# Scheduling of the output stores in the last layer-norm stage: first-half stores go through a short queue on the sync engine

A Trainium2 kernel in raw Bass for eight cores, reviewed for correctness before it was run.

## The reference

~~~python
import numpy as np
import jax
import jax.numpy as jnp
def _softmax(x, axis=-1):
    return jax.nn.softmax(x, axis=axis)
def _gelu(x):
    return jax.nn.gelu(x, approximate=True)
def _silu(x):
    return jax.nn.silu(x)
def _sigmoid(x):
    return jax.nn.sigmoid(x)
def _layernorm(x, axis=-1, eps=1e-5):
    m = jnp.mean(x, axis=axis, keepdims=True)
    v = jnp.var(x, axis=axis, keepdims=True)
    return (x - m) / jnp.sqrt(v + eps)
def _scatter_add(tgt, idx, src, axis=0):
    return tgt.at[idx].add(src)
def _segment_sum(src, seg, n):
    return jax.ops.segment_sum(src, seg, n)
kernel_name = 'mk_seq_postln_d1_jaxref_1024_c2f0b5'
def setup_inputs(seed: int = 0):
    np.random.seed(seed)
    _w = jnp.asarray
    def _L0_attn_setup():
        import jax, jax.numpy as jnp
        import numpy as np
        import math
        D = 1024
        key = jax.random.key(seed)
        ks = jax.random.split(key, 5)
        B, S = (4, 2048)
        scale = 1.0 / math.sqrt(D)
        x = jax.random.normal(ks[0], (B, S, D), dtype=jnp.float32)
        W_qkv = jax.random.normal(ks[1], (D, 3 * D), dtype=jnp.float32) * scale
        b_qkv = jax.random.normal(ks[2], (3 * D,), dtype=jnp.float32) * 0.01
        W_out = jax.random.normal(ks[3], (D, D), dtype=jnp.float32) * scale
        b_out = jax.random.normal(ks[4], (D,), dtype=jnp.float32) * 0.01
        return {'x': x, 'W_qkv': W_qkv, 'b_qkv': b_qkv, 'W_out': W_out, 'b_out': b_out}
    _L0_attn_in = _L0_attn_setup()
    def _L0_ffn_setup():
        import jax, jax.numpy as jnp
        import numpy as np
        DM, NE, ES, ESZ = (1024, 16, 4, 64)
        BATCH, SEQ = (8, 2048)
        key = jax.random.key(seed)
        k = jax.random.split(key, 5)
        scale = 0.02
        return {'x': jax.random.normal(k[0], (BATCH, SEQ, DM), dtype=jnp.float32), 'controller': jax.random.normal(k[1], (DM, NE, ES), dtype=jnp.float32) * scale, 'f1': jax.random.normal(k[2], (DM, NE, ES, ESZ), dtype=jnp.float32) * scale, 'f2': jax.random.normal(k[3], (NE, ES, ESZ, DM), dtype=jnp.float32) * scale, 'bias': jax.random.normal(k[4], (NE, ES, ESZ), dtype=jnp.float32) * scale}
    _L0_ffn_in = _L0_ffn_setup()
    _d = {
        "L0_attn_x": _L0_attn_in["x"],
        "L0_attn_W_qkv": _L0_attn_in["W_qkv"],
        "L0_attn_b_qkv": _L0_attn_in["b_qkv"],
        "L0_attn_W_out": _L0_attn_in["W_out"],
        "L0_attn_b_out": _L0_attn_in["b_out"],
        "L0_ffn_controller": _L0_ffn_in["controller"],
        "L0_ffn_f1": _L0_ffn_in["f1"],
        "L0_ffn_f2": _L0_ffn_in["f2"],
        "L0_ffn_bias": _L0_ffn_in["bias"],
    }
    _x0 = _d["L0_attn_x"]
    _d["L0_attn_x"] = jax.random.normal(jax.random.fold_in(jax.random.key(seed), 1), (8, 4096, 1024), dtype=_x0.dtype)
    del _x0
    return _d
def reference(L0_attn_x, L0_attn_W_qkv, L0_attn_b_qkv, L0_attn_W_out, L0_attn_b_out, L0_ffn_controller, L0_ffn_f1, L0_ffn_f2, L0_ffn_bias):
    def _L0_attn_ref(x, W_qkv, b_qkv, W_out, b_out):
        import jax, jax.numpy as jnp
        import numpy as np
        import math
        D = 1024
        qkv = x @ W_qkv + b_qkv
        q, k, v = jnp.split(qkv, 3, axis=-1)
        inv_sqrt_d = 1.0 / math.sqrt(D)
        scores = jnp.einsum('bqd,bkd->bqk', q, k) * inv_sqrt_d
        attn = jax.nn.softmax(scores, axis=-1)
        ctx = jnp.einsum('bqk,bkd->bqd', attn, v)
        return ctx @ W_out + b_out
    def _L0_ffn_ref(x, controller, f1, f2, bias):
        import jax, jax.numpy as jnp
        import numpy as np
        DM, NE, ES, ESZ = (1024, 16, 4, 64)
        BATCH, SEQ = (8, 2048)
        ne = controller.shape[1]
        d = x.shape[-1]
        grouped = x.reshape(x.shape[:-2] + (-1, ne, d))
        logits = jnp.einsum('...btd,des->...btes', grouped, controller)
        tie = jnp.linspace(0.0, 1e-06, ne, dtype=logits.dtype).reshape(ne, 1, 1)
        logits = logits + tie
        perm = (logits == jnp.max(logits, axis=-3, keepdims=True)).astype(x.dtype)
        sel = jnp.einsum('...btd,...btes->...besd', grouped, perm)
        inner = jax.nn.relu(jnp.einsum('...besd,desf->...besf', sel, f1) + bias)
        inter = jnp.einsum('...besf,esfd->...besd', inner, f2)
        out = jnp.einsum('...besd,...btes->...btd', inter, perm)
        return out.reshape(x.shape)
    x = L0_attn_x
    x = _layernorm(x + _L0_attn_ref(x, L0_attn_W_qkv, L0_attn_b_qkv, L0_attn_W_out, L0_attn_b_out), axis=-1)
    x = _layernorm(x + _L0_ffn_ref(x, L0_ffn_controller, L0_ffn_f1, L0_ffn_f2, L0_ffn_bias), axis=-1)
    return x
~~~

## The kernel before

This version passed the check below.

~~~python
import numpy as np
import ml_dtypes
from contextlib import ExitStack
import concourse.bass as bass
import concourse.mybir as mybir
from concourse.bass_utils import run_bass_kernel_spmd
F32 = mybir.dt.float32
BF16 = mybir.dt.bfloat16
AF = mybir.ActivationFunctionType
ALU = mybir.AluOpType
AX = mybir.AxisListType
S = 4096
D = 1024
NC = 8
ES = 64
FW = 64
G = S // 16
NT = S // 128
NH = 2 * NT
SCALE = 1.0 / 32.0
class Line:
    def __init__(self, sem):
        self.sem = sem
        self.n = 0
        self.ops = []
        self.passed = {}
    def wait(self, *tokens):
        for t in tokens:
            if t is not None and t[1] > self.passed.get(t[0], 0):
                self.passed[t[0]] = t[1]
                self.ops.append(("wait", t[0], t[1]))
    def do(self, fn):
        self.ops.append(("do", fn, None))
    def mark(self, fn):
        self.n += 1
        self.ops.append(("mark", fn, self.sem))
        return (self.sem, self.n)
def build_nc():
    nc = bass.Bass("TRN2", target_bir_lowering=False)
    def din(name, shape, dt=F32):
        return nc.dram_tensor(name, shape, dt, kind="ExternalInput").ap()
    x_d = din("x", [S, D])
    xt_d = din("xt", [D, S])
    wqt_d = din("wqt", [D, D])
    wkt_d = din("wkt", [D, D])
    wvt_d = din("wvt", [D, D])
    wo_d = din("wo", [D, D])
    bcol_d = din("bcol", [128, 24])
    bout_d = din("bout_t", [128, D])
    ctrl_d = din("ctrl", [128, NC * 128])
    f1_d = din("f1", [32 * 128, 1024])
    f2_d = din("f2", [ES * FW, D])
    fbias_d = din("fbias_t", [128, 32])
    tie_d = din("tie", [128, 136])
    glmask_d = din("glmask", [128, 8])
    ident_d = din("ident", [128, 128], BF16)
    y_d = nc.dram_tensor("y", [S, D], F32, kind="ExternalOutput").ap()
    hsp_d = nc.dram_tensor("hsp", [S, D], BF16, kind="Internal").ap()
    f1b_d = nc.dram_tensor("f1b", [32 * 128, 1024], BF16, kind="Internal").ap()
    f2b_d = nc.dram_tensor("f2b", [ES * FW, D], BF16, kind="Internal").ap()
    stack = ExitStack()
    def sb(name, shape, dt):
        return stack.enter_context(nc.sbuf_tensor(name, shape, dt))
    A = sb("arenaA", [128, 32768], BF16)
    B = sb("xT", [128, 32768], BF16)
    V = sb("vw", [128, 32768], BF16)
    WC = sb("wcrow", [128, 1024], F32)
    PC = sb("permC", [128, S], BF16)
    CB = sb("ctrlb", [128, NC * 128], BF16)
    IDT = sb("identb", [128, 128], BF16)
    FBT = sb("fbias", [128, 32], F32)
    GLM = sb("glm", [128, 8], F32)
    BC = sb("bcols", [128, 24], F32)
    BCB = sb("bcolsb", [128, 24], BF16)
    UB = sb("ubias", [128, 8], F32)
    SM = sb("small", [128, 64], F32)
    BN = sb("bnbuf", [128, 160], F32)
    PS = stack.enter_context(nc.psum_tensor("ps", [128, 4096], F32))
    def bank(i):
        return PS[:, i * 512:(i + 1) * 512]
    WV, WO, W2, AM = 0, 8192, 16384, 24576
    QP, P, PT, XR, HB, HT, RT = 0, 4096, 6144, 10240, 16384, 18432, 20480
    XRF = A[:, XR:XR + 6144].bitcast(F32)
    LGF = A[:, RT:RT + 544].bitcast(F32)
    LG = LGF[:, 0:128]
    TIE = LGF[:, 128:256]
    PEN = LGF[:, 256:264]
    GMX = LGF[:, 264:272]
    SCR = A[:, RT + 544:RT + 1568]
    PTM = A[:, 22528:24576]
    WQ, WK, STG = 0, 8192, 16384
    STF = V[:, STG:STG + 16384].bitcast(F32)
    CO = PC[:, 0:2048].bitcast(F32)
    EPS = SM[:, 0:1]
    T, VE, C, GP, SP = Line("sT"), Line("sV"), Line("sC"), Line("sG"), Line("sS")
    chans = {}
    def dma(q, chan, dst, src, **kw):
        chans[chan] = chans.get(chan, 0) + 16
        q.ops.append(("dma", lambda e, d=dst, s=src, k=kw: e.dma_start(d, s, **k), chan))
        return (chan, chans[chan])
    def mm(out, lhsT, rhs, first, last, mark=False, **kw):
        fn = lambda e, o=out, l=lhsT, r=rhs, a=first, z=last, k=kw: e.matmul(o, l, r, start=a, stop=z, **k)
        if mark:
            return T.mark(fn)
        T.do(fn)
    def tpose(out, src, ident):
        return T.mark(lambda e, o=out, s=src, i=ident: e.transpose(o, s, i))
    def act(out, src, func, **kw):
        return C.mark(lambda e, o=out, s=src, f=func, k=kw: e.activation(o, s, f, **k))
    def ve(method, *a, **kw):
        return VE.mark(lambda e, m=method, a=a, k=kw: m(e, *a, **k))
    copy = lambda e, *a, **k: e.tensor_copy(*a, **k)
    tt = lambda e, *a, **k: e.tensor_tensor(*a, **k)
    ts = lambda e, *a, **k: e.tensor_scalar(*a, **k)
    stt = lambda e, *a, **k: e.scalar_tensor_tensor(*a, **k)
    rmax = lambda e, *a, **k: e.reduce_max(*a, **k)
    recip = lambda e, *a, **k: e.reciprocal(*a, **k)
    bns = lambda e, *a, **k: e.bn_stats(*a, **k)
    bna = lambda e, *a, **k: e.bn_aggr(*a, **k)
    mset = lambda e, *a, **k: e.memset(*a, **k)
    d_bc = dma(C, "bc", BC[:], bcol_d)
    d_id = dma(C, "id", IDT[:], ident_d)
    d_bo = dma(C, "bo", WC[:], bout_d)
    d_fb = dma(C, "fb", FBT[:], fbias_d)
    d_gl = dma(C, "gl", GLM[:], glmask_d)
    d_cb = dma(GP, "cb", CB[:], ctrl_d)
    t_eps = ve(mset, EPS, 1e-5)
    VE.wait(d_bc)
    t_bcb = ve(copy, BCB[:], BC[:])
    feeds = []
    for d in range(NC):
        feeds.append((wkt_d[d * 128:(d + 1) * 128, :], V[:, WK + d * 1024:WK + (d + 1) * 1024]))
        feeds.append((wqt_d[d * 128:(d + 1) * 128, :], V[:, WQ + d * 1024:WQ + (d + 1) * 1024]))
    for d in range(NC):
        feeds.append((wvt_d[d * 128:(d + 1) * 128, :], A[:, WV + d * 1024:WV + (d + 1) * 1024]))
        feeds.append((wo_d[d * 128:(d + 1) * 128, :], A[:, WO + d * 1024:WO + (d + 1) * 1024]))
    for b in range(4):
        for c in range(NC):
            feeds.append((xt_d[c * 128:(c + 1) * 128, b * 1024:(b + 1) * 1024],
                          B[:, c * S + b * 1024:c * S + (b + 1) * 1024]))
    fed = [None] * len(feeds)
    def feed(j):
        src, dst = feeds[j]
        slot = STF[:, (j % 8) * 1024:(j % 8 + 1) * 1024]
        if j >= 8:
            SP.wait(fed[j - 8])
        landed = dma(SP, "st%d" % (j % 8), slot, src)
        if j % 2 == 0:
            VE.wait(landed)
            fed[j] = ve(copy, dst, slot)
        else:
            C.wait(landed)
            fed[j] = act(dst, slot, AF.Identity)
    bank_free = [None] * 8
    def product(dst, left, right, first_feed, part):
        for d in range(NC):
            T.wait(fed[first_feed + 2 * d], fed[first_feed + 2 * d + 1])
            for r in range(4):
                for h in range(2):
                    bk = r * 2 + h
                    if d == 0:
                        T.wait(bank_free[bk])
                    row = part * 4 + r
                    done = mm(bank(bk), left(d)[:, row * 128:(row + 1) * 128],
                              right(d)[:, h * 512:(h + 1) * 512], d == 0, d == NC - 1, mark=True)
                    if d == NC - 1:
                        out = A[:, dst + row * 1024 + h * 512:dst + row * 1024 + (h + 1) * 512]
                        yield bk, done, out
    def evacuate(triples):
        toks = []
        for n, (bk, done, out) in enumerate(triples):
            if n % 2 == 0:
                VE.wait(done)
                bank_free[bk] = ve(copy, out, bank(bk))
            else:
                C.wait(done)
                bank_free[bk] = act(out, bank(bk), AF.Identity)
            toks.append(bank_free[bk])
        return toks
    wk = lambda d: V[:, WK + d * 1024:WK + (d + 1) * 1024]
    wq = lambda d: V[:, WQ + d * 1024:WQ + (d + 1) * 1024]
    wv = lambda d: A[:, WV + d * 1024:WV + (d + 1) * 1024]
    wo = lambda d: A[:, WO + d * 1024:WO + (d + 1) * 1024]
    for j in range(16):
        feed(j)
    am_done = evacuate(list(product(AM, wq, wk, 0, 0)))
    for j in range(16, 24):
        feed(j)
    am_done += evacuate(list(product(AM, wq, wk, 0, 1)))
    for j in range(24, 32):
        feed(j)
    T.wait(t_bcb, bank_free[0], bank_free[1], bank_free[2])
    for m in range(NC):
        for d in range(NC):
            t_u = mm(bank(0)[:, m:m + 1], wk(d)[:, m * 128:(m + 1) * 128], BCB[:, d:d + 1],
                     d == 0, d == NC - 1, mark=(d == NC - 1))
    for h in range(2):
        for d in range(NC):
            t_wc = mm(bank(1 + h), BCB[:, 8 + d:9 + d].broadcast_to([128, 128]),
                      wq(d)[:, h * 512:(h + 1) * 512], d == 0, d == NC - 1, mark=(d == NC - 1))
    T.wait(bank_free[3], bank_free[4], fed[17], fed[19], fed[21], fed[23], fed[25], fed[27], fed[29], fed[31])
    for h in range(2):
        for d in range(NC):
            t_co = mm(bank(3 + h), BCB[:, 16 + d:17 + d].broadcast_to([128, 128]),
                      wo(d)[:, h * 512:(h + 1) * 512], d == 0, d == NC - 1, mark=(d == NC - 1))
    VE.wait(t_u)
    t_ub = ve(copy, UB[:], bank(0)[:, 0:8])
    VE.wait(t_co, d_bo)
    t_co2 = ve(tt, CO, PS[:, 3 * 512:5 * 512], WC[:], ALU.add)
    VE.wait(t_wc, t_co2)
    t_wcs = ve(copy, WC[:], PS[:, 512:3 * 512])
    bank_free[0], bank_free[1], bank_free[2] = t_ub, t_wcs, t_wcs
    bank_free[3], bank_free[4] = t_co2, t_co2
    w2_done = evacuate(list(product(W2, wv, wo, 16, 0)))
    for j in range(32, 40):
        feed(j)
    w2_done += evacuate(list(product(W2, wv, wo, 16, 1)))
    for j in range(40, 48):
        feed(j)
    T.wait(*w2_done)
    for t in range(NT):
        if t % 8 == 0:
            b = t // 8
            T.wait(*[fed[32 + b * 8 + c] for c in range(NC)])
            if b in (1, 2):
                for j in range(40 + b * 8, 48 + b * 8):
                    feed(j)
        if t == 16:
            VE.wait(*fed)
        for h in range(2):
            bk = (t * 2 + h) % 8
            T.wait(bank_free[bk])
            for c in range(NC):
                done = mm(bank(bk), B[:, c * S + t * 128:c * S + (t + 1) * 128],
                          A[:, W2 + c * 1024 + h * 512:W2 + c * 1024 + (h + 1) * 512],
                          c == 0, c == NC - 1, mark=(c == NC - 1))
            VE.wait(done)
            bank_free[bk] = ve(tt, V[:, t * 1024 + h * 512:t * 1024 + (h + 1) * 512],
                               bank(bk), CO[:, h * 512:(h + 1) * 512], ALU.add)
    v_done = t_co_used = bank_free[7]
    v_T = done
    cast_tok = [None, None]
    casts = [0]
    def cast_piece(n):
        if n < 32:
            cast_tok[0] = dma(GP, "fc1", f1b_d[n * 128:(n + 1) * 128, :], f1_d[n * 128:(n + 1) * 128, :])
        else:
            m = n - 32
            cast_tok[1] = dma(GP, "fc2", f2b_d[m * 128:(m + 1) * 128, :], f2_d[m * 128:(m + 1) * 128, :])
    XV = lambda i: XRF[:, (i % 3) * 1024:(i % 3 + 1) * 1024]
    HV = lambda i: A[:, HB + (i % 2) * 1024:HB + (i % 2 + 1) * 1024]
    HTV = lambda i: A[:, HT + (i % 2) * 1024:HT + (i % 2 + 1) * 1024]
    def sm(i, k, n=1):
        o = 4 + (i % 2) * 28 + k
        return SM[:, o:o + n]
    x_land = [None] * NT
    xr_free = [None] * NT
    c_tok = [None] * NT
    mx_tok = {}
    nb_tok = {}
    ex_tok = {}
    pt_tok = {}
    ct_tok = {}
    fac_tok = [None] * NT
    w_tok = [None] * NT
    m1_tok = [None] * NT
    m2_tok = [None] * NT
    agg_tok = [None] * NT
    rs_tok = [None] * NT
    h_tok = [None] * NT
    ht_tok = [None] * NT
    hst_tok = [None] * NT
    lgm_tok = [None] * NT
    lg_tok = [None] * NT
    prm_tok = [None] * NT
    ptr_tok = [None] * NT
    ptm_tok = [None] * NT
    d_tie = [None]
    def load_x(i):
        if i < NT:
            SP.wait(xr_free[i - 3] if i >= 3 else v_T)
            x_land[i] = dma(SP, "xr%d" % (i % 3), XV(i), x_d[i * 128:(i + 1) * 128, :])
    q_done = [None]
    def q_block(b):
        for m in range(NC):
            bk = m % 4
            T.wait(bank_free[bk])
            for c in range(NC):
                done = mm(bank(bk), A[:, AM + c * 1024 + m * 128:AM + c * 1024 + (m + 1) * 128],
                          B[:, c * S + b * 512:c * S + (b + 1) * 512], c == 0, c == NC - 1, mark=(c == NC - 1))
            q_done[0] = done
            C.wait(done)
            bank_free[bk] = act(A[:, QP + m * 512:QP + (m + 1) * 512], bank(bk), AF.Identity, bias=UB[:, m:m + 1])
        return bank_free[3]
    def scores(n):
        i, h = n // 2, n % 2
        for kb in range(4):
            T.wait(bank_free[kb])
            for c in range(NC):
                done = mm(bank(kb), A[:, QP + c * 512 + (i % 4) * 128:QP + c * 512 + (i % 4 + 1) * 128],
                          B[:, c * S + h * 2048 + kb * 512:c * S + h * 2048 + (kb + 1) * 512],
                          c == 0, c == NC - 1, mark=(c == NC - 1))
            mx_tok[n, kb] = done
    def maximum(n, kb):
        VE.wait(mx_tok[n, kb])
        mx_tok[n, kb] = ve(rmax, sm(n // 2, kb), bank(kb), AX.X)
    def row_const(i):
        VE.wait(x_land[i], t_wcs, c_tok[i - 1] if i >= 1 else None)
        c_tok[i] = ve(stt, SCR, XV(i), 1.0, WC[:], ALU.mult, ALU.mult, accum_out=sm(i, 5))
    def half_bias(n):
        i, h = n // 2, n % 2
        VE.wait(mx_tok[n, 3], ex_tok.get((n - 1, 1)))
        t = ve(rmax, sm(i, 4), sm(i, 0, 4), AX.X)
        VE.wait(t)
        t = ve(tt, sm(i, 6 + h), sm(i, 4), sm(i, 5), ALU.add)
        VE.wait(t)
        nb_tok[n] = ve(ts, sm(i, 8), sm(i, 6 + h), sm(i, 5), -SCALE, ALU.subtract, ALU.mult)
    def exponent(n):
        i, h = n // 2, n % 2
        C.wait(nb_tok[n])
        for p in range(2):
            C.wait(pt_tok.get((n - 1, p)))
            ex_tok[n, p] = act(A[:, P + p * 1024:P + (p + 1) * 1024], PS[:, p * 1024:(p + 1) * 1024], AF.Exp,
                               bias=sm(i, 8), scale=SCALE, accum_out=sm(i, 10 + 2 * h + p))
            bank_free[2 * p] = bank_free[2 * p + 1] = ex_tok[n, p]
    def turn(n):
        for p in range(2):
            SP.wait(ex_tok[n, p], ct_tok.get(n - 2))
            dst = A[:, PT + (n % 2) * 2048 + p * 1024:PT + (n % 2) * 2048 + (p + 1) * 1024].rearrange(
                "p (c r) -> p c r", c=8)
            pt_tok[n, p] = dma(SP, "pt%d" % ((n % 2) * 2 + p), dst, A[:, P + p * 1024:P + (p + 1) * 1024],
                               transpose=True)
    def context(n):
        i, h = n // 2, n % 2
        for kt in range(16):
            if kt % 8 == 0:
                T.wait(pt_tok[n, kt // 8])
            for v in range(2):
                bk = 4 + 2 * h + v
                if kt == 0:
                    T.wait(bank_free[bk])
                done = mm(bank(bk), A[:, PT + (n % 2) * 2048 + kt * 128:PT + (n % 2) * 2048 + (kt + 1) * 128],
                          V[:, (h * 16 + kt) * 1024 + v * 512:(h * 16 + kt) * 1024 + (v + 1) * 512],
                          kt == 0, kt == 15, mark=(kt == 15))
        ct_tok[n] = done
    def weights_of(i):
        VE.wait(nb_tok[2 * i], nb_tok[2 * i + 1])
        t = ve(tt, sm(i, 14), sm(i, 6), sm(i, 7), ALU.max)
        VE.wait(t)
        t = ve(ts, sm(i, 15), sm(i, 14), -SCALE, None, ALU.mult)
        C.wait(t)
        t = act(sm(i, 16, 2), sm(i, 6, 2), AF.Exp, bias=sm(i, 15), scale=SCALE)
        VE.wait(t, ex_tok[2 * i + 1, 1])
        t = ve(tt, sm(i, 18, 2), sm(i, 10, 4).rearrange("p (h t) -> p h t", t=2)[:, :, 0],
               sm(i, 10, 4).rearrange("p (h t) -> p h t", t=2)[:, :, 1], ALU.add)
        VE.wait(t)
        t = ve(tt, sm(i, 18, 2), sm(i, 18, 2), sm(i, 16, 2), ALU.mult)
        VE.wait(t)
        t = ve(tt, sm(i, 20), sm(i, 18), sm(i, 19), ALU.add)
        VE.wait(t)
        t = ve(recip, sm(i, 21), sm(i, 20))
        VE.wait(t)
        w_tok[i] = ve(ts, sm(i, 22, 2), sm(i, 16, 2), sm(i, 21), None, ALU.mult)
    def merge1(i):
        VE.wait(ct_tok[2 * i], w_tok[i], x_land[i])
        m1_tok[i] = ve(stt, XV(i), PS[:, 4 * 512:6 * 512], sm(i, 22), XV(i), ALU.mult, ALU.add)
        bank_free[4] = bank_free[5] = m1_tok[i]
    def merge2(i):
        VE.wait(ct_tok[2 * i + 1], m1_tok[i])
        m2_tok[i] = ve(stt, XV(i), PS[:, 6 * 512:8 * 512], sm(i, 23), XV(i), ALU.mult, ALU.add)
        bank_free[6] = bank_free[7] = m2_tok[i]
    def stats(i):
        VE.wait(m2_tok[i])
        o = (i % 2) * 16
        ve(bns, BN[:, o:o + 6], XV(i)[:, 0:512])
        t = ve(bns, BN[:, o + 6:o + 12], XV(i)[:, 512:1024])
        VE.wait(t)
        agg_tok[i] = ve(bna, BN[:, o + 12:o + 14], BN[:, o:o + 12])
    def rstd(i):
        o = (i % 2) * 16
        C.wait(agg_tok[i], t_eps)
        t = act(BN[:, o + 14:o + 15], BN[:, o + 13:o + 14], AF.Ln, bias=EPS)
        C.wait(t)
        rs_tok[i] = act(BN[:, o + 14:o + 15], BN[:, o + 14:o + 15], AF.Exp, scale=-0.5)
    def normal(i):
        o = (i % 2) * 16
        VE.wait(rs_tok[i], hst_tok[i - 2] if i >= 2 else None, ht_tok[i - 2] if i >= 2 else None)
        h_tok[i] = ve(ts, HV(i), XV(i), BN[:, o + 12:o + 13], BN[:, o + 14:o + 15], ALU.subtract, ALU.mult)
        xr_free[i] = h_tok[i]
    def store_h(i):
        GP.wait(h_tok[i])
        hst_tok[i] = dma(GP, "h%d" % (i % 2), hsp_d[i * 128:(i + 1) * 128, :], HV(i))
        SP.wait(h_tok[i], lgm_tok[i - 2] if i >= 2 else None)
        ht_tok[i] = dma(SP, "ht%d" % (i % 2), HTV(i).rearrange("p (c r) -> p c r", c=8), HV(i), transpose=True)
    def chosen_bank(i):
        return (3, 3) if i == NT - 1 else (6, 4)
    def logits(i):
        bk = chosen_bank(i)[0]
        T.wait(ht_tok[i], bank_free[bk], d_cb)
        for c in range(NC):
            done = mm(bank(bk)[:, 0:128], CB[:, c * 128:(c + 1) * 128], HTV(i)[:, c * 128:(c + 1) * 128],
                      c == 0, c == NC - 1, mark=(c == NC - 1))
        lgm_tok[i] = done
    def choose(i):
        bk = chosen_bank(i)[0]
        VE.wait(lgm_tok[i], d_tie[0])
        t = ve(tt, LG, bank(bk)[:, 0:128], TIE, ALU.add)
        bank_free[bk] = t
        VE.wait(t)
        l3 = LG.rearrange("p (g t) -> p g t", t=16)
        t = ve(rmax, GMX, l3, AX.X)
        VE.wait(t)
        t = ve(tt, GMX, GMX, PEN, ALU.add)
        VE.wait(t, t_co_used)
        prm_tok[i] = ve(tt, PC[:, i * 128:(i + 1) * 128].rearrange("p (g t) -> p g t", t=16), l3,
                        GMX.unsqueeze(2).broadcast_to([128, 8, 16]), ALU.is_equal)
    def turn_perm(i):
        bk = chosen_bank(i)[1]
        T.wait(prm_tok[i], bank_free[bk], d_id)
        ptr_tok[i] = tpose(bank(bk)[:, 0:64].bitcast(BF16), PC[:, i * 128:(i + 1) * 128], IDT[:])
    def keep_perm(i):
        VE.wait(ptr_tok[i])
        bk = chosen_bank(i)[1]
        v = bank(bk)[:, 0:64].bitcast(BF16).rearrange("p (q g e) -> p q e g", q=2, g=2)
        ptm_tok[i] = ve(rmax, PTM[:, i * 64:(i + 1) * 64].rearrange("p (q e) -> p q e", q=2), v, AX.X)
        bank_free[bk] = ptm_tok[i]
    SEL, INN, PB, F1S = 0, 8192, (24576, 16384), 28672
    INP, YS = (0, 16384), 24576
    YF = A[:, YS:YS + 8192].bitcast(F32)
    ST, MV, RS, SH = 32, 128, 144, 152
    hl_tok = {}
    pb_tok = {}
    g_tok = {}
    sel_tok = {}
    f1_ld = [None] * 32
    f1_tok = {}
    f2_ld = []
    in_tok = {}
    s_tok = {}
    inp_tok = {}
    sw_tok = [None] * 16
    co_tok = [None] * 64
    hr_ld = [None] * 64
    st_tok = [None] * 64
    ag_tok = [None] * NT
    ln2_tok = [None] * 8
    sh_tok = [None] * 8
    po_tok = [None] * 64
    y_dma = [None] * 64
    am_free = [None]
    def load_h(k, lo, hi, half):
        SP.wait(mx_tok[NH - 1, 3], pt_tok[NH - 1, 0], pt_tok[NH - 1, 1], *[hst_tok[t] for t in range(lo, hi)])
        cols = slice(half * 512, half * 512 + 512)
        tok = dma(SP, "hl%d" % (k + 10 * half),
                  B[:, lo * 1024:hi * 1024].rearrange("p (t d) -> p t d", d=1024)[:, :, cols],
                  hsp_d[lo * 128:hi * 128, :].rearrange("(t p) d -> p t d", p=128)[:, :, cols])
        for t in range(lo, hi):
            hl_tok[t, half] = tok
    h_parts = [(g, 4 * g, 4 * g + 4) for g in range(7)] + [(7, 28, 30), (8, 30, 31), (9, 31, 32)]
    def choices(ec, b):
        GP.wait(*[ptm_tok[t] for t in range(b * 8, b * 8 + 8)])
        GP.wait(d_gl, am_free[0])
        if ec == 1:
            GP.wait(hst_tok[NT - 1], hst_tok[NT - 2], ht_tok[NT - 1], ht_tok[NT - 2], lgm_tok[NT - 1])
        if ec >= 2:
            GP.wait(g_tok[(ec - 2) * 8 + 7, 2 * b + 1])
        o = PB[ec % 2] + b * 1024
        dst = A[:, o:o + 1024].rearrange("p (t g e i) -> p t g e i", t=8, g=2, e=16)
        src = PTM[:, b * 512:(b + 1) * 512].rearrange("p (t e) -> p t e", t=8)[:, :, ec * 16:(ec + 1) * 16]
        for g in range(2):
            pb_tok[ec, b] = GP.mark(lambda e, d=dst[:, :, g], s=src, g=g: e.tensor_tensor(
                d, s.unsqueeze(3).broadcast_to([128, 8, 16, 4]),
                GLM[:, g * 4:(g + 1) * 4].unsqueeze(1).unsqueeze(1).broadcast_to([128, 8, 16, 4]), ALU.mult))
    def gather(u, b, q):
        ec, c = u // 8, u % 8
        bk = b % 4 if u >= 3 or b >= 6 else b % 3
        T.wait(bank_free[bk], pb_tok[ec, b // 2])
        for k in range(4):
            t = b * 4 + k
            T.wait(hl_tok[t, c // 4])
            o = PB[ec % 2] + t * 128
            done = mm(bank(bk)[:, k * 128:(k + 1) * 128],
                      B[:, t * 1024 + c * 128:t * 1024 + (c + 1) * 128], A[:, o:o + 128],
                      k == 0, k == 3, mark=(k == 3))
        g_tok[u, b] = done
        src = bank(bk).rearrange("p (t x i) -> p x t i", t=4, i=4)
        o = SEL + (u % 2) * 4096
        dst = A[:, o:o + 4096].rearrange("p (x b t i) -> p x b t i", x=32, b=8, i=4)[:, :, b]
        q.wait(done, f1_tok.get((u - 2, b >= 6)))
        if q is C:
            tok = act(dst, src, AF.Identity)
        else:
            tok = ve(copy, dst, src)
        bank_free[bk] = tok
        sel_tok[u, b] = tok
    def load_f1(u):
        SP.wait(am_free[0], cast_tok[0], f1_tok.get((u - 4, True)))
        o = F1S + (u % 4) * 1024
        f1_ld[u] = dma(SP, "f1%d" % (u % 4), A[:, o:o + 1024], f1b_d[u * 128:(u + 1) * 128, :])
    def product1(u, parts=(0, 1)):
        ec, c = u // 8, u % 8
        lo, hi = (0 if 0 in parts else 96), (128 if 1 in parts else 96)
        T.wait(f1_ld[u], *[sel_tok[u, b] for b in range(lo // 16, hi // 16)])
        o = F1S + (u % 4) * 1024
        sel = A[:, SEL + (u % 2) * 4096:SEL + (u % 2 + 1) * 4096].rearrange("p (g e n) -> p g e n", g=2, e=16)
        for pl in range(8):
            if c == 0 and pl % 2 == 0:
                T.wait(bank_free[4 + pl // 2])
            out = PS[:, 2048 + pl * 256:2048 + (pl + 1) * 256].rearrange("p (g n) -> p g n", g=2)
            for r in range(2):
                pos = 4 * (pl // 2) + 2 * r + pl % 2
                done = mm(out[64 * r:64 * r + 64, :, lo:hi], A[:, o + (pl * 2 + r) * 64:o + (pl * 2 + r + 1) * 64],
                          sel[:, :, pos, lo:hi], c == 0 and pl % 2 == 0 and lo == 0, c == 7 and pl % 2 == 1,
                          mark=(pl == 7 and r == 1))
        for k in parts:
            f1_tok[u, k == 1] = done
    def rectify(ec):
        for pl in range(8):
            pr = ec * 8 + pl
            q = C if (pl // 2) % 2 == 0 else VE
            q.wait(f1_tok[ec * 8 + 7, True], d_fb)
            src = PS[:, 2048 + pl * 256:2048 + (pl + 1) * 256].rearrange("p (g b i) -> p g b i", g=2, b=4)
            dst = A[:, INN + pr * 256:INN + (pr + 1) * 256].rearrange("p (b g i) -> p g b i", g=2, b=4)
            if q is C:
                tok = act(dst, src, AF.Relu, bias=FBT[:, pr:pr + 1])
            else:
                tok = ve(ts, dst, src, FBT[:, pr:pr + 1], 0.0, ALU.add, ALU.max)
            in_tok[pr] = tok
            bank_free[4 + pl // 2] = tok
    def load_f2(k):
        SP.wait(ct_tok[NH - 1], cast_tok[1])
        f2_ld.append(dma(SP, "f2%d" % k, V[:, k * 4096:(k + 1) * 4096].rearrange("p (r d) -> p r d", d=1024),
                         f2b_d[k * 512:(k + 1) * 512, :].rearrange("(r p) d -> p r d", p=128)))
    def unit(j, k, q):
        b, dq, b0 = j // 4, j % 4, (k % 2) * 2
        T.wait(bank_free[b0], bank_free[b0 + 1])
        for m in range(2):
            for h in range(2):
                for r in range(2):
                    pr = h * 16 + 2 * k + m
                    T.wait(f2_ld[pr // 4], in_tok[pr])
                    lo, hi = 64 * r, 64 * r + 64
                    done = mm(PS[64 * h:64 * h + 64, (b0 + r) * 512 + m * 256:(b0 + r) * 512 + (m + 1) * 256],
                              A[lo:hi, INN + pr * 256 + b * 64:INN + pr * 256 + (b + 1) * 64],
                              V[lo:hi, pr * 1024 + dq * 256:pr * 1024 + (dq + 1) * 256],
                              m == 0, m == 1, mark=(m == 1 and h == 1 and r == 1))
        src = PS[:, b0 * 512:b0 * 512 + 1024].rearrange("p (e d w) -> p d e w", e=4, w=2)
        o = INP[j % 2]
        dst = A[:, o:o + 8192].rearrange("p (d e w) -> p d e w", e=32, w=2)[:, :, 4 * k:4 * k + 4]
        q.wait(done, sw_tok[j - 2] if j >= 2 else None, f1_tok[31, True], g_tok[31, 7])
        if q is C:
            tok = act(dst, src, AF.Identity)
        else:
            tok = ve(copy, dst, src)
        bank_free[b0] = bank_free[b0 + 1] = tok
        inp_tok[j, k] = tok
    def swap(j):
        VE.wait(*[inp_tok[j, k] for k in range(8)])
        VE.wait(g_tok[31, 7], co_tok[(j // 2 - 2) * 8 + 7] if j >= 4 else None)
        o, half = INP[j % 2], j // 2 % 2
        src = A[:, o:o + 8192].bitcast(F32).rearrange("p (d g w) -> p d g w", g=16, w=2)
        dst = B[:, half * 16384:(half + 1) * 16384].bitcast(F32).rearrange("p (g d w) -> p d g w", g=16, w=2)
        sw_tok[j] = ve(lambda e, *a: e.transpose(*a), dst[:, (j % 2) * 128:(j % 2 + 1) * 128], src)
    def place(m):
        s, i = m // 8, m % 8
        return s // 2, i, s % 2, s // 2 * 8 + i
    def hrv(m):
        return CB[:, (m % 2) * 512:(m % 2 + 1) * 512]
    def load_hr(m):
        b, i, half, t = place(m)
        SP.wait(lgm_tok[NT - 1], co_tok[m - 2] if m >= 2 else None)
        hr_ld[m] = dma(SP, "hr%d" % (m % 2), hrv(m), hsp_d[t * 128:(t + 1) * 128, half * 512:(half + 1) * 512])
    def combine(m):
        b, i, half, t = place(m)
        bk = 4 + m % 4
        T.wait(bank_free[bk], hr_ld[m], sw_tok[m // 8 * 2], sw_tok[m // 8 * 2 + 1])
        mm(bank(bk), IDT[:], hrv(m), True, False)
        vals = B[:, half * 16384:(half + 1) * 16384].rearrange("p (g d k w) -> p g d k w", g=16, k=2, w=2)
        for k in range(4):
            done = mm(bank(bk)[32 * k:32 * k + 32, :], PC[:, t * 128 + k * 32:t * 128 + (k + 1) * 32],
                      vals[:, 2 * i + k // 2, :, k % 2], False, True, mark=(k == 3), tile_position=(0, 32 * k))
        co_tok[m] = done
        if m + 2 < 64:
            load_hr(m + 2)
    def stats2(m):
        b, i, half, t = place(m)
        o = ST + i * 12 + half * 6
        VE.wait(co_tok[m], ag_tok[t - 8] if t >= 8 else None)
        st_tok[m] = ve(bns, BN[:, o:o + 6], bank(4 + m % 4))
        if half:
            VE.wait(st_tok[m], st_tok[m - 8], po_tok[m - 16] if m >= 16 else None, pool_tok[m - 16] if m >= 16 else None)
            ag_tok[t] = ve(bna, BN[:, MV + i * 2:MV + i * 2 + 2], BN[:, ST + i * 12:ST + i * 12 + 12])
    def rstd2(g):
        b, q = g // 2, g % 2
        C.wait(*[ag_tok[b * 8 + q * 4 + i] for i in range(4)])
        C.wait(*[po_tok[max((b - 1) * 16 + 8 + q * 4 + i, 0)] for i in range(4)])
        if b:
            C.wait(*[pool_tok[(b - 1) * 16 + 8 + q * 4 + i] for i in range(4)])
        rs = BN[:, RS + q * 4:RS + q * 4 + 4]
        var = BN[:, MV:MV + 16].rearrange("p (i w) -> p i w", w=2)[:, q * 4:q * 4 + 4, 1]
        k = act(rs, var, AF.Ln, bias=EPS)
        C.wait(k)
        ln2_tok[g] = act(rs, rs, AF.Exp, scale=-0.5)
    def shift2(g):
        b, q = g // 2, g % 2
        mean = BN[:, MV:MV + 16].rearrange("p (i w) -> p i w", w=2)[:, q * 4:q * 4 + 4, 0]
        VE.wait(ln2_tok[g])
        sh_tok[g] = ve(stt, BN[:, SH + q * 4:SH + q * 4 + 4], mean, -1.0, BN[:, RS + q * 4:RS + q * 4 + 4],
                       ALU.mult, ALU.mult)
    pool_tok = [None] * 64
    def finish2(m):
        b, i, half, t = place(m)
        first = YF[:, i * 512:(i + 1) * 512]
        bk = 4 + m % 4
        if not half:
            C.wait(st_tok[m], y_dma[m - 16] if m >= 16 else f1_tok[31, True])
            po_tok[m] = act(first, bank(bk), AF.Identity)
        else:
            second = WC[:, (m % 2) * 512:(m % 2 + 1) * 512]
            o = MV + i * 2
            C.wait(sh_tok[t // 4], y_dma[last_second[m % 2]] if last_second[m % 2] else c_tok[NT - 1])
            last_second[m % 2] = m
            po_tok[m] = act(second, bank(bk), AF.Identity, scale=BN[:, RS + i:RS + i + 1], bias=BN[:, SH + i:SH + i + 1])
            GP.wait(sh_tok[t // 4], po_tok[m - 8])
            pool_tok[m] = GP.mark(lambda e, f=first, o=o, i=i: e.tensor_scalar(
                f, f, BN[:, o:o + 1], BN[:, RS + i:RS + i + 1], ALU.subtract, ALU.mult))
            SP.wait(po_tok[m])
            y_dma[m] = dma(SP, "yb%d" % (m % 2), y_d[t * 128:(t + 1) * 128, 512:1024], second)
            SP.wait(pool_tok[m])
            y_dma[m - 8] = dma(SP, "ya%d" % i, y_d[t * 128:(t + 1) * 128, 0:512], first)
        bank_free[bk] = po_tok[m]
    last_second = [None, None]
    SP.wait(v_T)
    d_tie[0] = dma(SP, "tie", LGF[:, 128:264], tie_d)
    for i in range(3):
        load_x(i)
    T.wait(t_ub, v_done)
    q_block(0)
    row_const(0)
    T.wait(bank_free[3])
    scores(0)
    for kb in range(4):
        maximum(0, kb)
    half_bias(0)
    exponent(0)
    turn(0)
    for n in range(NH + 2):
        e = n + 1
        if e < NH:
            if e % 8 == 0:
                T.wait(q_block(e // 8))
                am_free[0] = q_done[0]
            scores(e)
        first = n >= 1 and n % 2 == 1 and (n - 1) // 2 < NT
        second = n >= 2 and n % 2 == 0 and (n - 2) // 2 < NT
        if first:
            merge1((n - 1) // 2)
        if second:
            merge2((n - 2) // 2)
        if e < NH:
            maximum(e, 0)
        if second:
            stats((n - 2) // 2)
            rstd((n - 2) // 2)
        if e < NH:
            maximum(e, 1)
        if n >= 3 and n % 2 == 1:
            choose((n - 3) // 2)
        if n >= 4 and n % 2 == 0:
            keep_perm((n - 4) // 2)
        if second:
            normal((n - 2) // 2)
            store_h((n - 2) // 2)
            load_x((n - 2) // 2 + 3)
        if e < NH:
            maximum(e, 2)
            maximum(e, 3)
            if e % 2 == 0:
                row_const(e // 2)
            half_bias(e)
            exponent(e)
            if e % 2 == 1:
                weights_of(e // 2)
            turn(e)
        if n < NH:
            GP.wait(ct_tok.get(n - 1))
            while casts[0] < min(64, (n + 1) * 64 // 52):
                cast_piece(casts[0])
                casts[0] += 1
            context(n)
        if n == 58:
            for u in range(4):
                load_f1(u)
            for b in range(3):
                choices(0, b)
        if e == NH - 1:
            for part in h_parts[:9]:
                load_h(*part, 0)
        if n == NH:
            load_h(*h_parts[9], 0)
            for part in h_parts:
                load_h(*part, 1)
            for b in range(6):
                gather(0, b, C)
            product1(0, (0,))
            for b in range(6):
                gather(1, b, C if b % 2 == 0 else VE)
        if n >= 2 and n % 2 == 0 and (n - 2) // 2 < NT:
            logits((n - 2) // 2)
        if n == NH:
            product1(1, (0,))
        if n == NH + 1:
            for b in range(6):
                gather(2, b, C)
        if n >= 3 and n % 2 == 1:
            turn_perm((n - 3) // 2)
    keep_perm(NT - 1)
    product1(2, (0,))
    choices(0, 3)
    for u in range(3):
        gather(u, 6, C)
        gather(u, 7, VE)
        if u > 0:
            product1(u - 1, (1,))
    for u in range(3, 33):
        if u < 32 and u % 8 == 3 and u // 8 < 3:
            for b in range(4):
                choices(u // 8 + 1, b)
        if u < 32:
            for b in range(4):
                gather(u, b, C if b % 2 == 0 else VE)
        product1(u - 1, (1,) if u == 3 else (0, 1))
        if u < 32:
            for b in range(4, 8):
                gather(u, b, C if b % 2 == 0 or (u % 2 == 0 and b == 7) else VE)
        if u + 3 < 32 or u == 3:
            for w in range(4 if u == 3 else u + 3, u + 4):
                load_f1(w)
        if u % 3 == 0 and u // 3 <= 8:
            load_f2(u // 3 - 1)
        if u % 8 == 0:
            rectify(u // 8 - 1)
    load_hr(0)
    load_hr(1)
    for j in range(20):
        make, new, old = j < 16, 0 <= j - 3 < 16, 0 <= j - 4 < 16
        turned = 1 <= j <= 16
        norm = old and (j - 4) % 4 >= 2
        g = (j - 4) // 4 * 2 + (j - 4) % 2
        if norm:
            rstd2(g)
        for k in range(8):
            if k == 2 and norm:
                shift2(g)
            if make:
                by_vector = k % 2 == 0 if j < 3 else k == 0 or (k == 2 and not norm)
                unit(j, k, VE if by_vector else C)
            if k == 2 and turned:
                swap(j - 1)
            if 3 <= k <= 6:
                if old:
                    finish2((j - 4) * 4 + k - 3)
                if new:
                    combine((j - 3) * 4 + k - 3)
        if new:
            for i in range(4):
                stats2((j - 3) * 4 + i)
    for c, v in chans.items():
        GP.wait((c, v))
    for q in (T, VE, C):
        GP.wait((q.sem, q.n))
    names = [q.sem for q in (T, VE, C, GP, SP)] + list(chans)
    sems = {s: stack.enter_context(nc.semaphore(s)) for s in names}
    def run(q, e):
        for kind, a, b in q.ops:
            if kind == "wait":
                e.wait_ge(sems[a], b)
            elif kind == "do":
                a(e)
            elif kind == "mark":
                a(e).then_inc(sems[b], 1)
            else:
                a(e).then_inc(sems[b], 16)
    block = stack.enter_context(nc.Block())
    with stack:
        block.tensor(lambda e: run(T, e))
        block.vector(lambda e: run(VE, e))
        block.scalar(lambda e: run(C, e))
        block.gpsimd(lambda e: run(GP, e))
        block.sync(lambda e: run(SP, e))
    return nc
def _lay_out(W_qkv, b_qkv, W_out, b_out, controller, f1, f2, fbias):
    f32 = lambda a: np.asarray(a, np.float32)
    cc = np.ascontiguousarray
    w = f32(W_qkv)
    b = f32(b_qkv)
    half, place = np.meshgrid(np.arange(2), np.arange(32), indexing="ij")
    es_at = ((half * 16 + 2 * (place // 4) + place % 2) * 2 + (place // 2) % 2)
    rows = np.repeat(es_at[:, None, :], 2, axis=1).reshape(128)
    ctrl = f32(controller).reshape(NC, 128, ES)[:, :, rows].transpose(1, 0, 2).reshape(128, NC * 128)
    tie = np.tile(np.linspace(0.0, 1e-6, 16, dtype=np.float32), (128, 8))
    parity = np.arange(128)[:, None] // 32 % 2
    pen = np.where(np.arange(8)[None, :] % 2 == parity, 0.0, 1e30).astype(np.float32)
    tie = np.concatenate([tie, pen], axis=1)
    group = np.array([(j % 4) * 2 + j // 4 for j in range(8)])
    return {
        "wqt": cc(w[:, 0:D].T), "wkt": cc(w[:, D:2 * D].T), "wvt": cc(w[:, 2 * D:3 * D].T),
        "wo": cc(f32(W_out)),
        "bcol": cc(b.reshape(24, 128).T),
        "bout_t": cc(np.tile(f32(b_out), (128, 1))),
        "ctrl": cc(ctrl),
        "f1": cc(f32(f1).reshape(NC, 128, 4, 1024).transpose(2, 0, 1, 3).reshape(32 * 128, 1024)),
        "f2": cc(f32(f2).reshape(ES * FW, D)),
        "fbias_t": cc(f32(fbias).reshape(32, 128).T),
        "tie": cc(tie),
        "glmask": cc((np.arange(128)[:, None] // 16 == group[None, :]).astype(np.float32)),
        "ident": cc(np.eye(128, dtype=ml_dtypes.bfloat16)),
    }
def kernel(L0_attn_x, L0_attn_W_qkv, L0_attn_b_qkv, L0_attn_W_out, L0_attn_b_out,
           L0_ffn_controller, L0_ffn_f1, L0_ffn_f2, L0_ffn_bias):
    x = np.asarray(L0_attn_x, dtype=np.float32)
    shared = _lay_out(L0_attn_W_qkv, L0_attn_b_qkv, L0_attn_W_out, L0_attn_b_out,
                      L0_ffn_controller, L0_ffn_f1, L0_ffn_f2, L0_ffn_bias)
    nc = build_nc()
    in_maps = []
    for b in range(x.shape[0]):
        m = dict(shared)
        m["x"] = np.ascontiguousarray(x[b])
        m["xt"] = np.ascontiguousarray(x[b].T)
        in_maps.append(m)
    res = run_bass_kernel_spmd(nc, in_maps, core_ids=list(range(x.shape[0])))
    return np.stack([np.asarray(r["y"], np.float32) for r in res.results], axis=0)
~~~

## The change

The final stage writes each finished 128-row tile in two column halves. The second half comes from the Scalar engine and the first half from GpSimd, which normalises it in place. In the version before, the sync queue waited for GpSimd right after issuing the second-half store, which held up later stores and `load_hr` loads behind the slower engine. The change puts first-half stores in a list, `firsts`, issues each one about two tiles later when its GpSimd result should be ready, and empties the list in the last trip.

~~~diff
--- before.py
+++ after.py
@@ -625,12 +625,17 @@
             pool_tok[m] = GP.mark(lambda e, f=first, o=o, i=i: e.tensor_scalar(
                 f, f, BN[:, o:o + 1], BN[:, RS + i:RS + i + 1], ALU.subtract, ALU.mult))
             SP.wait(po_tok[m])
             y_dma[m] = dma(SP, "yb%d" % (m % 2), y_d[t * 128:(t + 1) * 128, 512:1024], second)
-            SP.wait(pool_tok[m])
-            y_dma[m - 8] = dma(SP, "ya%d" % i, y_d[t * 128:(t + 1) * 128, 0:512], first)
+            firsts.append(m)
         bank_free[bk] = po_tok[m]
     last_second = [None, None]
+    firsts = []
+    def store_first():
+        m = firsts.pop(0)
+        b, i, half, t = place(m)
+        SP.wait(pool_tok[m])
+        y_dma[m - 8] = dma(SP, "ya%d" % i, y_d[t * 128:(t + 1) * 128, 0:512], YF[:, i * 512:(i + 1) * 512])
     SP.wait(v_T)
     d_tie[0] = dma(SP, "tie", LGF[:, 128:264], tie_d)
     for i in range(3):
         load_x(i)
@@ -761,8 +766,12 @@
                 if old:
                     finish2((j - 4) * 4 + k - 3)
                 if new:
                     combine((j - 3) * 4 + k - 3)
+                if len(firsts) > 2:
+                    store_first()
+        while j == 19 and firsts or len(firsts) > 2:
+            store_first()
         if new:
             for i in range(4):
                 stats2((j - 3) * 4 + i)
     for c, v in chans.items():
~~~

## The check

The check is the build for the chip, then a run in the instruction-level simulator with its race detector on. The run must end, and the outputs must be finite and agree with the reference within bounds. The ways it can end:

A. it passes
B. a data race: two accesses to the same memory (SBUF, PSUM or DRAM) that nothing orders, a PSUM bank conflict among them
C. a semaphore race: a wait that different increments can meet, or an increment or clear that is not ordered with a wait and can change what the wait sees
D. deadlock or hang: instructions wait on each other for ever, whether the build finds the cycle, the simulator stops, or the run times out
E. NaN or inf turns up in an output or on the way
F. wrong values: finite, but they differ from the reference by more than the check allows
G. a read of memory that was never written or still holds another tile's data, or an access out of bounds
H. the build refuses the kernel: no space, an operand or instruction that the hardware rules do not allow, or a check of the builder such as low-precision accumulation
I. the chip stops the program with an error

## The review, before the run

The change moves one DMA and, with it, the moment at which `y_dma[m - 8]` receives its token. The main question is who reads that token and when.

**Reader of the token.** `finish2` for a first half does `C.wait(st_tok[m], y_dma[m - 16] if m >= 16 else f1_tok[31, True])` and then writes `first`, the slot `YF[:, i * 512:(i + 1) * 512]`. There are eight slots, reused every 16 values of `m`. `Line.wait` skips a token that is `None`, so a token not yet assigned when this line is traced produces no wait and no error.

**Trace of `firsts`.** `finish2` handles `m = (j-4)*4 + k-3`.
- j=6 handles m=8..11. The list reaches three at m=10 and pops 8, then m=11 pops 9. `y_dma[0]` and `y_dma[1]` are set.
- j=7 handles m=12..15 and pops 10, 11, 12, 13. `y_dma[2..5]` are set and `firsts == [14, 15]`.
- j=8 handles m=16..19, all first halves. Nothing is appended and the length stays 2, so nothing pops. Their tokens `y_dma[0..3]` exist.
- j=9 handles m=20..23. Tokens 4 and 5 exist, but `y_dma[6]` and `y_dma[7]` are still `None`. The closing `while` does nothing either, because the length is 2 and j is not 19.

`finish2(22)` and `finish2(23)` therefore write `YF` slots 6 and 7 with no wait on the previous use. Entry 14 is popped only at j=10, when m=24 is appended. The pattern repeats for 30/31 and 46/47. Only the final block is flushed properly.

**Is there another path?** The previous users of slot 6 are the GpSimd in-place `tensor_scalar` of m=14 and the `ya6` DMA.
- `pool_tok[14]` reaches the Scalar engine through `rstd2(3)` at j=11, the vector engine through `stats2` at the end of j=10, and the sync queue through `store_first` at j=10. All are later than `finish2(22)`.
- `st_tok[22]` comes from `stats2` at j=8, before any vector wait on those pool tokens.
- Waiting on `y_dma[5]` proves only `pool_tok[13]`.

So the Scalar write of m=22 and the GpSimd read and write of m=14 share the same SBUF bytes with no order. The Trainium skill's architecture page says engines run their own streams and synchronise only through semaphores.

A second pair loses its guard through `po_tok[22]`. The late `ya6` store of m=14 reads slot 6, while the GpSimd operation of m=30 waits only for `sh_tok[3]` and `po_tok[22]`. `po_tok[22]` no longer implies that this DMA has finished.

**Values.** The late store is issued after `SP.wait(po_tok[24])`, which implies that Scalar operation 22 is complete. Rows of tile 6, columns 0:512, thus receive tile 14's data, normally not yet normalised. Tiles 7, 14, 15, 22 and 23 suffer likewise. If the detector stayed silent, the comparison would fail.

**Checked and safe.**
- The second-half buffer in `WC` still has its token assigned at once, and `last_second` is unchanged.
- `BN` scale and mean reuse is still guarded by the pool waits in `rstd2` and `stats2`.
- PSUM banks still free on `po_tok`; the DMA move does not touch them.
- Deadlock: every pop sits behind sync waits on `co_tok` and `po_tok` from earlier work, and Scalar waits only on tokens already traced.
- The j=19 flush empties the list. The final GpSimd waits use channel totals, so every `ya` store is counted. Of the `ya6` channel only the full total is waited on.
- Shapes, dtypes and DRAM ranges are those of the old store, and `firsts` is defined before its first use.

The place that deserves the least trust is the `len(firsts) > 2` threshold against the `y_dma[m - 16]` wait. Two entries stay queued across the eight first-half trips that reuse their slots. The race detector should object during the run, before outputs are compared.

Chances: A 2%, B 79%, C 2%, D 1%, E 1%, F 14%, G 1%, H 0%, I 0%.

Forecast: B

## The result

The version failed with a data race.

~~~text
RaceCondition: Single-core race (core 0)
WRITE(arenaA) without proper synchronization with prior op WRITE(arenaA) which is Pool instruction #140, but this WRITE is only synchronized with Pool instructions through #139.
Prior Instruction I-14586 :  PL TensorScalarPtr out=[dt.float32@arenaA_set+15360:[[16384, 128], [1, 512]]] in=[dt.float32@arenaA_set+15360:[[16384, 128], [1, 512]], dt.float32@bnbuf_set+140:[[160, 128], [1, 1]], dt.float32@bnbuf_set+150:[[160, 128], [1, 1]]] op0=AluOpType.subtract reverse0=False op1=AluOpType.mult reverse1=False apply_transpose=False is_tensor_scalar_addr=False is_scalar_tensor_tensor=False is_tensor_tensor_scan=False negate_second_output=False  update:S[sG]++1
Current Instruction I-14077 : ACT Activation out=[dt.float32@arenaA_set+15360:[[16384, 128], [1, 512]]] in=[dt.float32@ps_set+3072:[[4096, 128], [1, 512]], 0, 1, 0] func=ActivationFunctionType.Identity  update:S[sC]++1
~~~

## The repair

A later version passed the same check. Against the failing version:

~~~diff
--- before.py
+++ after.py
@@ -769,7 +769,7 @@
                     combine((j - 3) * 4 + k - 3)
                 if len(firsts) > 2:
                     store_first()
-        while j == 19 and firsts or len(firsts) > 2:
+        while firsts:
             store_first()
         if new:
             for i in range(4):
~~~

## Why

**The lines.** The change takes the assignment of `y_dma[m - 8]` out of `finish2` and puts it in `store_first`, which is called only when `len(firsts) > 2`, or at the end of trip j=19 until the list is empty. The reader did not move. A first-half `finish2` still does `C.wait(st_tok[m], y_dma[m - 16] if m >= 16 else f1_tok[31, True])` before it writes `first`. `Line.wait` skips a token that is `None`, so a token that is not yet assigned drops the wait silently.

**The count.** `finish2` runs for m = (j-4)*4 + k-3.
- j=6 appends 8 to 11 and pops 8 and 9.
- j=7 appends 12 to 15 and pops 10 to 13. `y_dma[2]` to `y_dma[5]` now exist and `firsts` is `[14, 15]`.
- j=8 and j=9 handle m=16 to 23, all first halves. Nothing is appended, the length stays 2, and nothing pops.
- At j=9, `finish2(22)` asks for `y_dma[6]` and finds `None`. `finish2(23)` does the same with `y_dma[7]`.

Entry 14 is popped only at j=10, after `finish2(24)` has appended 24.

**How the message follows.** `YS` is 24576 in bf16, which is 12288 in float32. The address +15360 is 3072 further on, so it is slot i=6. The Pool scalars at `bnbuf` +140 and +150 are `MV + 12` and `RS + 6`, again i=6. The Activation reads `ps` +3072, which is bank 6, and `4 + m % 4` is 6 for m=22. It carries no scale or bias operand, so it is the first-half copy.

The latest Pool work that Scalar has proof of comes through `y_dma[5]`, waited for at m=21, whose store followed `SP.wait(pool_tok[13])`. The next Pool operation, m=14, is unproved. That is the step from #139 to #140.

The operands alone would also fit m=38 against m=30 or m=54 against m=46. The pair 22 and 14 is the first in code order. How the checker numbers Pool instructions is not shown.

**The repair.** The single changed line, `while firsts:`, empties the list at the end of the k loop in every trip. Entries 14 and 15 are issued at the end of j=7, so `y_dma[6]` and `y_dma[7]` exist before j=9 is traced.

`finish2(22)` then waits for the store of slot 6, which itself waited for `pool_tok[14]`. The Pool operation, its store and the Scalar write are in one chain. The same holds for 30 and 31, and for 46 and 47.

This is a cure, not a silencing. It also restores the guard of the other pair: the Pool operation of m=30 waits for `po_tok[22]`, which now comes after the old store.

The pop inside the k loop, `if len(firsts) > 2:`, is unchanged. The lag of up to two entries therefore survives inside a trip and no longer crosses its end.

**Not settled.** The run stopped at the first race, so the values were not compared. The code says they would differ: the store of entry 14 sits on the sync queue behind `SP.wait(po_tok[24])`, after Scalar's write of m=22. No timings are shown, so what the shorter lag costs or keeps is unknown.

## On a chip

Yes. By the code, the late store of tile 6 is issued only after Scalar has overwritten the slot with tile 14's data, so columns 0:512 of that tile's rows would be wrong; tiles 7, 14, 15, 22 and 23 would fare the same. This rests on the order of waits in the code and on the Trainium skill's architecture page, by which engines are ordered only through semaphores; it was not run on a chip.

## The review in hindsight

The review chose B and named the cause. The deciding step was to ask who reads `y_dma[m - 8]` after its assignment moved, to note that `Line.wait` skips `None`, and to count the list: "the length stays 2, so nothing pops". Its statement that waiting on `y_dma[5]` "proves only `pool_tok[13]`" agrees with the message, where the write is synchronised through the Pool instruction just before the one it collides with.

It also looked for another path by which `pool_tok[14]` could reach Scalar in time. It found that `rstd2(3)`, `stats2` and `store_first` all come too late, which closed the case.

One wording is loose: "the eight first-half trips" are eight calls of `finish2` in two trips, j=8 and j=9. The trace above that sentence counts them rightly.

## What to carry to other kernels

When an issue is deferred into a queue, the completion token it yields is deferred too. List every wait that reads the token and count whether it is assigned before that wait is built. Where the builder skips a missing token, a late assignment removes the wait without any error. A queue with a length threshold must have issued each entry before the code that reuses that entry's buffer is traced, in every block and not only in the last, and the reuse must still be ordered after the entry's completion, here by a wait on its token.
